# A change to a kernel

A Trainium2 kernel in raw Bass. Each change is traced through the code before it is run; then its result is given, and at the end why.

## The inputs

The reference program's inputs, by name, type and shape:

~~~text
L0_attn_x: float32 [8, 256, 128]
L0_attn_W_Q: float32 [128, 128]
L0_attn_W_K: float32 [128, 128]
L0_attn_W_V: float32 [128, 128]
L0_attn_W_O: float32 [128, 128]
L0_ffn_shared_gate: float32 [256, 128]
L0_ffn_shared_up: float32 [256, 128]
L0_ffn_shared_down: float32 [128, 256]
L0_ffn_gate_w: float32 [8, 128, 256]
L0_ffn_up_w: float32 [8, 128, 256]
L0_ffn_down_w: float32 [8, 256, 128]
L0_ffn_router_w: float32 [8, 128]
L0_ffn_routing_bias: float32 [8]
~~~

## The kernel

This version passes the check below. Parts that the changes do not touch are left out, as marked.

~~~python
import concourse.bass as bass
from concourse import mybir
from contextlib import ExitStack
def attention_moe_kernel(nc, x, w_proj, w_gu, w_dn, r_bias, rope, pick, shapes, out, xs, ys):
    fp32 = mybir.dt.float32
    fr = mybir.dt.float32r
    i32 = mybir.dt.int32
    ALU = mybir.AluOpType
    ACT = mybir.ActivationFunctionType
    AX = mybir.AxisListType
    TOK, D = x.shape
    NE = 8
    NX = NE + 1
    BLK = 512
    NB = TOK // BLK
    T = TOK // 128
    TB = BLK // 128
    SEQ = 256
    HEADS, HD = 16, 8
    SCALE = HD ** -0.5
    EPS = 1e-5
    PV, PO, PR = 512, 640, 768
    WP = w_proj.shape[1]
    TERMS = 3 * HD
    TERMS_MAX = TERMS + 2
    NT = 40
    BATCHES = [0, 4, 4, 2]
    assert sum(BATCHES) * 4 == NT and NT * 128 == xs.shape[0]
    PER = BATCHES[1]
    with ExitStack() as ctx:
        def sb(name, shape, dt=fp32):
            return ctx.enter_context(nc.sbuf_tensor(name, shape, dt))
        def sem(name):
            return ctx.enter_context(nc.semaphore(name))
        xr = sb("xr", [128, T, 128])
# ... lines 36 to 42 left out
        sel = sb("sel", [128, 16, 128], fr)
# ... lines 44 to 47 left out
        qst = sb("qst", [128, 4, BLK], fr)
        kst = sb("kst", [128, 4, BLK], fr)
        mx = sb("mx", [128, 128])
        one = sb("one", [128, 128])
        nmh = sb("nmh", [64, 128], fr)
        nml = sb("nml", [64, 128], fr)
# ... lines 54 to 58 left out
        vh = sb("vh", [128, 2, BLK], fr)
        vl = sb("vl", [128, 2, BLK], fr)
# ... lines 61 to 93 left out
        fin = cn.rearrange("p t n -> p (t n)")
        ident, tri, kone = cst[:, 0:128], cst[:, 128:256], cst[:, 256:257]
        steps, ramp = cst[:, 257:273], cst[0:1, 273:273 + NT]
        sc = ctx.enter_context(nc.psum_tensor("sc", [128, 4, 512], fp32))
        gu_p = ctx.enter_context(nc.psum_tensor("gu_p", [128, 2, 512], fp32))
        acc = ctx.enter_context(nc.psum_tensor("acc", [128, 512], fp32))
        misc = ctx.enter_context(nc.psum_tensor("misc", [128, 512], fp32))
        def sems(names):
            return [sem(n) for n in names.split()]
# ... lines 103 to 109 left out
        rt_ok, lg_ok, en_ok, mask_ok, cnt_ok, pos_ok, te_ok, sent = sems("rt_ok lg_ok en_ok mask_ok cnt_ok pos_ok te_ok sent")
        v_ok, vall_ok = sems("v_ok vall_ok")
        proj_ok, rope_ok, qk_ok, vh_ok, vl_ok = sems("proj_ok rope_ok qk_ok vh_ok vl_ok")
        pick_ok, qst_ok, kst_ok, vaug_ok = sems("pick_ok qst_ok kst_ok vaug_ok")
        a_ok, mx_ok, mt_ok, nmh_ok, nml_ok, mrow_ok = sems("a_ok mx_ok mt_ok nmh_ok nml_ok mrow_ok")
        b_ok, ex_ok, pv_ok, cx_ok, ct_ok, rc_ok, cn_ok = sems("b_ok ex_ok pv_ok cx_ok ct_ok rc_ok cn_ok")
        cnt2_ok, ch_ok, cl_ok, f_ok, ft_ok, o_ok, st_out = sems("cnt2_ok ch_ok cl_ok f_ok ft_ok o_ok st_out")
        g_ok, u_ok, silu_ok, h_ok, down_ok = sems("g_ok u_ok silu_ok h_ok down_ok")
        tx_ok, txh_ok, txl_ok, tg_ok, ts_ok, th_ok = sems("tx_ok txh_ok txl_ok tg_ok ts_ok th_ok")
        tht_ok, tt_ok, tdn_ok, ty_ok = sems("tht_ok tt_ok tdn_ok ty_ok")
# ... lines 120 to 126 left out
        def tok(n):
            return bass.ds(n * BLK, BLK)
        def after(eng, sem_, count):
            if not isinstance(count, int) or count > 0:
                eng.wait_ge(sem_, count)
        def bank_of(w, hb):
            return (4 * w + hb) % 4
        def tiles(n):
            return 4 * BATCHES[n] if isinstance(n, int) else 4 * PER
        def batch0(n):
            return sum(BATCHES[:n]) if isinstance(n, int) else (n - 1) * PER
        def rows_bank(b):
            return gu_p[:, 1, :] if b == 0 else acc[:, :]
        def late(n):
            return isinstance(n, int) and n == NB - 1
        def shared_banks(n, u):
            return (gu_p[:, 0, :], gu_p[:, 1, :]) if late(n) and u == 1 else (acc[:, :], misc[:, :])
        def stored(eng, it, b):
            eng.wait_ge(y_st[b % 2], (batch0(it) // 2 + b // 2 + 1) * 16 if isinstance(it, int) else (it - 1) * 8 * PER + (b // 2 + 1) * 16)
        block = ctx.enter_context(nc.Block())
        @block.sync
        def _(sp):
            for j in range(4):
                sp.dma_start(xr[:, 4 * j:4 * j + 4, :], x_v[:, 4 * j:4 * j + 4, :]).then_inc(ld_x[j], 16)
                if j == 0:
                    sp.dma_start(cst[:, :], shapes).then_inc(ld_c, 16)
            sp.dma_start(rbias[:, :], r_bias.rearrange("(a e) -> a e", a=1).to_broadcast([128, NE])).then_inc(ld_rb, 16)
            sp.dma_start(rope_t[:, :, :], rope).then_inc(ld_rope, 16)
            sp.wait_ge(zero_ok, 1)
            sp.dma_start(xs_v, mx[:, :].rearrange("p (a d) -> p a d", a=1).to_broadcast([128, NT, 128])).then_inc(xs0, 16)
            sp.dma_start(dn[:, :], w_dn).then_inc(ld_dn, 16)
            def load_rows(q, b):
                sp.dma_start(xs_t[:, b % 2, :, :], xs_v[:, bass.ds(q * 4, 4), :]).then_inc(ld_xs[b % 2], 16)
            def store_rows(q, b):
                sp.wait_ge(ty_ok, q + 1)
                sp.dma_start(ys_v[:, bass.ds(q * 4, 4), :], yb[:, b % 2, :].rearrange("p (j d) -> p j d", j=4)).then_inc(y_st[b % 2], 16)
            def body(it, last):
                for b in range(2, tiles(it) // 4):
                    sp.wait_ge(tx_ok, batch0(it) + b - 1)
                    load_rows(batch0(it) + b, b)
                for b in range(tiles(it) // 4):
                    store_rows(batch0(it) + b, b)
                sp.wait_ge(nml_ok, it + 1)
                sp.wait_ge(nmh_ok, it + 1)
                sp.dma_start(qst.bitcast(fp32)[TERMS:TERMS + 97:32, :, :], nmh.bitcast(fp32)[:, :]).then_inc(mrow_ok, 16)
                sp.dma_start(qst.bitcast(fp32)[TERMS + 1:TERMS + 98:32, :, :], nml.bitcast(fp32)[:, :]).then_inc(mrow_ok, 16)
                if not last:
                    if isinstance(it, int):
                        sp.wait_ge(sent, 16 * 2 * T)
                    for b in range(2):
                        load_rows(batch0(it + 1) + b, b)
# ... lines 178 to 217 left out
            def body(it, last):
                if not last:
                    rope_sum(it + 1, 0)
                    low_part(it + 1, 0)
                    rope_sum(it + 1, 1)
                    low_part(it + 1, 1)
                    if isinstance(it, int):
                        for t in range(13, T):
                            send(t)
                    values(it + 1)
# ... lines 228 to 239 left out
        def _(act):
# ... lines 241 to 251 left out
            def gate_up_high(e):
                act.wait_ge(ld_gu[e // 3], 16)
                cols = slice(512 * e, 512 * e + 512)
                act.activation(gu_h[:, cols], gu_raw[:, cols], ACT.Copy).then_inc(guh_ok, 1)
            for e in range(3):
                gate_up_high(e)
            for j in range(4):
                act.wait_ge(xt_ok, j + 1)
                act.activation(xh[:, tok(j)], sc[:, j, :], ACT.Copy).then_inc(xh_ok, 1)
            for e in range(3, 5):
                gate_up_high(e)
            def high_part(n, w):
                act.wait_ge(qk_ok, n * 2 + w + 1)
                act.activation(vh[:, w, :], rot[w][0], ACT.Copy).then_inc(vh_ok, 1)
            def k_rows(n, hb):
                act.wait_ge(pick_ok, n * 8 + 4 + hb + 1)
                act.activation(kst[:, hb, :], sc[:, bank_of(1, hb), :], ACT.Identity, bias=kone).then_inc(kst_ok, 1)
            high_part(0, 0)
            act.wait_ge(lg_ok, 1)
            act.activation(rt[:, 1, :], rt[:, 0, :], ACT.Exp, scale=-1.0).then_inc(en_ok, 1)
            gate_up_high(5)
            gate_up_high(6)
            high_part(0, 1)
            for j in range(4):
                act.wait_ge(v_ok, j + 1)
                act.activation(v_all[:, 4 * j:4 * j + 4, :], sc[:, j, :], ACT.Copy).then_inc(vall_ok, 1)
            for hb in range(4):
                k_rows(0, hb)
            gate_up_high(7)
            gate_up_high(8)
            act.wait_ge(gul_ok, NX)
            def tile_high(it, b):
                q = batch0(it) + b
                act.wait_ge(tx_ok, q + 1)
                if b >= 2:
                    act.wait_ge(tg_ok, (q - 1) * 4)
                act.activation(xth[:, b % 2, :], rows_bank(b), ACT.Copy).then_inc(txh_ok, 1)
            def tile_silu(it, s):
                i = batch0(it) * 4 + s
                act.wait_ge(tg_ok, i + 1)
                if s >= 2:
                    act.wait_ge(th_ok, i - 1)
                act.activation(sg_t[:, s % 2, :], gu_p[:, s % 2, 0:256], ACT.Silu).then_inc(ts_ok, 1)
            def tile_hidden_t(it, s):
                i = batch0(it) * 4 + s
                act.wait_ge(tht_ok, i + 1)
                if s >= 2:
                    act.wait_ge(tdn_ok, i - 1)
                act.activation(htb[:, s % 2, :], acc[:, 0:256], ACT.Copy).then_inc(tt_ok, 1)
            def tile_out(it, b):
                q = batch0(it) + b
                act.wait_ge(tdn_ok, q * 4 + 4)
                if b >= 2:
                    stored(act, it, b - 2)
                else:
                    act.wait_ge(ct_ok, it * 4)
                act.activation(yb[:, b % 2, :], misc[:, :], ACT.Copy).then_inc(ty_ok, 1)
            def silu(it, u):
                act.wait_ge(g_ok, it * 2 + u + 1)
                act.wait_ge(vl_ok, it * 2 + 2)
                act.activation(sg[:, u, :], shared_banks(it, u)[0], ACT.Silu).then_inc(silu_ok, 1)
            def body(it, last):
                n = tiles(it)
                for s in range(n + 2 if n else 0):
                    if s < n:
                        tile_silu(it, s)
                    if 1 <= s <= n:
                        tile_hidden_t(it, s - 1)
                    if s % 4 == 1 and s >= 5:
                        tile_out(it, (s - 5) // 4)
                    if s % 4 == 2 and s // 4 + 1 < n // 4:
                        tile_high(it, s // 4 + 1)
                act.wait_ge(mt_ok, it + 1)
                after(act, mrow_ok, it * 32)
                act.activation(nmh[:, :], sc[0:64, 0, 0:128], ACT.Copy, scale=-1.0).then_inc(nmh_ok, 1)
                silu(it, 0)
                if not last:
                    silu(it, 1)
                for p in range(16):
                    hb, g = p // 4, p % 4
                    act.wait_ge(b_ok, it * 16 + p + 1)
                    after(act, pv_ok, it * 4 + max(hb - 1, 0))
                    act.activation(pt[:, hb % 2, g, :, :], sc[:, 2 * (p % 2):2 * (p % 2) + 2, :], ACT.Exp, scale=SCALE).then_inc(ex_ok, 1)
                if last:
                    silu(it, 1)
                else:
                    tile_high(it + 1, 0)
                act.wait_ge(cnt2_ok, it + 1)
                act.activation(ch[:, :], misc[:, :], ACT.Copy).then_inc(ch_ok, 1)
                if not last:
                    for hb in range(4):
                        k_rows(it + 1, hb)
                act.wait_ge(down_ok, it + 1)
                act.activation(fin, acc[:, :], ACT.Copy).then_inc(f_ok, 1)
            body(0, False)
            with act.Fori(1, NB - 1) as it:
                body(it, False)
            body(NB - 1, True)
        @block.vector
        def _(dve):
            chain = [0]
            def link(ins):
                chain[0] += 1
                ins.then_inc(dve_chain, 1)
                dve.wait_ge(dve_chain, chain[0])
# ... lines 357 to 375 left out
            def rotate(n, w):
# ... lines 377 to 379 left out
                elif not (isinstance(n, int) and n == 0):
                    dve.wait_ge(h_ok, n * 2)
                dve.tensor_tensor(rot[w][0], gu_p[:, 0, :], rope_t[:, 0, :], ALU.mult)
                dve.tensor_tensor(rot[w][1], gu_p[:, 1, :], rope_t[:, 1, :], ALU.mult).then_inc(rope_ok, 1)
            def high_part(n, w):
                dve.wait_ge(qk_ok, n * 2 + w + 1)
                dve.wait_ge(pick_ok, n * 8)
                dve.tensor_copy(vh[:, w, :], rot[w][0]).then_inc(vh_ok, 1)
            def q_rows(n, hb):
                dve.wait_ge(pick_ok, n * 8 + hb + 1)
                dve.tensor_copy(qst[:, hb, :], sc[:, bank_of(0, hb), :]).then_inc(qst_ok, 1)
            te = lambda a: a.rearrange("p (t e) -> p t e", t=T)
            et = lambda a: a.rearrange("p (e t) -> p e t", e=NE)
            per_t = lambda a: a.rearrange("p e t -> p t e")
# ... lines 394 to 409 left out
            link(last_c)
            link(dve.tensor_reduce(te(rt[:, 0, :]), cmp_.rearrange("p f t e -> p t e f"), AX.X, ALU.add))
            dve.tensor_scalar(per_t(et(rt[:, 1, :])), te(rt[:, 0, :]), 2.5, None, ALU.is_lt).then_inc(mask_ok, 1)
            for hb in range(4):
                q_rows(0, hb)
            dve.wait_ge(mask_ok, 1)
            link(dve.tensor_tensor(per_t(et(rt[:, 2, :])), per_t(et(rt[:, 1, :])), prob, ALU.mult))
            link(dve.tensor_reduce(small[:, 0, :], per_t(et(rt[:, 2, :])), AX.X, ALU.add))
# ... lines 418 to 453 left out
            def tile_low(it, b):
                dve.wait_ge(txh_ok, batch0(it) + b + 1)
                dve.tensor_tensor(xtl[:, b % 2, :], rows_bank(b), xth.bitcast(fp32)[:, b % 2, :], ALU.subtract).then_inc(txl_ok, 1)
# ... lines 457 to 462 left out
            def hidden(it, u):
                dve.wait_ge(silu_ok, it * 2 + u + 1)
                dve.wait_ge(u_ok, it * 2 + u + 1)
                dve.tensor_tensor(hid[:, u, :], shared_banks(it, u)[1], sg[:, u, :], ALU.mult).then_inc(h_ok, 1)
            def maxima(it, a):
                dve.wait_ge(a_ok, it * 16 + a + 1)
                dve.tensor_reduce(mx[:, 4 * a:4 * a + 4], sc[:, 2 * (a % 2):2 * (a % 2) + 2, :].rearrange("p b (q k) -> p (b q) k", q=2),
                                  AX.X, ALU.max).then_inc(mx_ok, 1)
            def body(it, last):
                n = tiles(it)
                for s in range(16):
                    if s < n:
                        tile_hidden(it, s)
                    if s == 0:
                        if isinstance(it, int) and it == 0:
                            dve.wait_ge(xs0, 16)
                        after(dve, mt_ok, it)
                    maxima(it, s)
                    if s < n and s % 4 == 2 and s // 4 + 1 < n // 4:
                        tile_low(it, s // 4 + 1)
                dve.wait_ge(nmh_ok, it + 1)
                dve.scalar_tensor_tensor(out=nml[:, :], in0=sc[0:64, 0, 0:128], scalar=-1.0, in1=nmh.bitcast(fp32)[:, :],
                                         op0=ALU.mult, op1=ALU.subtract).then_inc(nml_ok, 1)
                hidden(it, 0)
                if not last:
                    hidden(it, 1)
                    rotate(it + 1, 0)
                    high_part(it + 1, 0)
                    rotate(it + 1, 1)
                    high_part(it + 1, 1)
                if n:
                    stored(dve, it, n // 4 - 2)
                    stored(dve, it, n // 4 - 1)
                for hb in range(4):
                    dve.wait_ge(pv_ok, it * 4 + hb + 1)
                    after(dve, ct_ok, it * 4)
                    dve.tensor_copy(cx[:, hb, :], (acc, misc)[hb % 2][:, :]).then_inc(cx_ok, 1)
                    if last and hb > 0:
                        combine(hb - 1)
                if last:
                    hidden(it, 1)
                else:
                    tile_low(it + 1, 0)
                after(dve, ft_ok, it)
                for t in range(TB):
                    dve.wait_ge(ct_ok, it * 4 + t + 1)
                    by_head = sc[:, t, :].rearrange("p (b g c) -> p b g c", g=4, c=32)
                    dve.reciprocal(rc[:, t, :].rearrange("p (b g) -> p b g", g=4), by_head[:, :, :, HD]).then_inc(rc_ok, 1)
                    dve.wait_ge(rc_ok, it * 4 + t + 1)
                    dve.tensor_tensor(cn[:, t, :].rearrange("p (g b d) -> p b g d", g=4, b=4), by_head[:, :, :, 0:HD],
                                      rc[:, t, :].rearrange("p (b g a) -> p b g a", g=4, a=1).to_broadcast([128, 4, 4, HD]),
                                      ALU.mult).then_inc(cn_ok, 1)
                dve.wait_ge(ch_ok, it + 1)
                dve.tensor_tensor(cl[:, :], misc[:, :], ch.bitcast(fp32)[:, :], ALU.subtract).then_inc(cl_ok, 1)
                if not last:
                    for hb in range(4):
                        q_rows(it + 1, hb)
                dve.wait_ge(ft_ok, it + 1)
                mine = xr[:, bass.ds(it * TB, TB), :]
                dve.tensor_tensor(mine, misc[:, :].rearrange("p (t d) -> p t d", t=TB), mine, ALU.add).then_inc(o_ok, 1)
            def combine(n):
                dve.wait_ge(got[n], 16 * 2 * TB)
                dve.wait_ge(o_ok, n + 1)
                for s in range(2):
                    for t in range(n * TB, n * TB + TB):
                        last_s = dve.scalar_tensor_tensor(out=xr[:, t, :], in0=y_got[:, s, t, :], scalar=w_tok[:, s, t:t + 1],
                                                          in1=xr[:, t, :], op0=ALU.mult, op1=ALU.add)
                    if s == 0:
                        link(last_s)
                last_s.then_inc(sum_ok, 1)
            body(0, False)
            with dve.Fori(1, NB - 1) as it:
                body(it, False)
            body(NB - 1, True)
            combine(NB - 1)
        @block.tensor
        def _(pe):
            def three(dst, lhs_h, lhs_l, rhs_h, rhs_l, start=True, stop=True):
                pe.matmul(dst, lhs_h, rhs_h, start=start, stop=False)
                pe.matmul(dst, lhs_h, rhs_l, start=False, stop=False)
                return pe.matmul(dst, lhs_l, rhs_h, start=False, stop=stop)
            def wp(c, n=128):
                return wp_h[:, c:c + n], wp_l[:, c:c + n]
            def project(n, w):
                for s in range(2):
                    last = three(gu_p[:, s, :], *wp((2 * w + s) * 128), xh[:, tok(n)], xl[:, tok(n)])
                last.then_inc(proj_ok, 1)
            def pick_rows(n):
                for w in range(2):
                    pe.wait_ge(vl_ok, n * 2 + w + 1)
                    for hb in range(4):
                        if w == 1:
                            pe.wait_ge(qst_ok, n * 4 + hb + 1)
                        dst = sc[:, bank_of(w, hb), :]
                        pe.matmul(dst, sel[:, 8 * w + hb, :], vh[:, w, :], start=True, stop=False)
                        pe.matmul(dst, sel[:, 8 * w + 4 + hb, :], vl[:, w, :], start=False, stop=True).then_inc(pick_ok, 1)
            pe.wait_ge(ld_c, 16)
            for j in range(4):
                for t in range(4 * j, 4 * j + 4):
# ... lines 562 to 581 left out
            pe.matmul(misc[:, 0:128], tri, rt[:, 1, :], start=True, stop=True)
            pe.matmul(misc[:, 128:256], one[:, :], rt[:, 1, :], start=True, stop=True).then_inc(cnt_ok, 1)
            pe.wait_ge(vall_ok, 4)
            pe.wait_ge(sel_ok, 1)
            pick_rows(0)
            pe.wait_ge(ld_dn, 16)
            pe.wait_ge(gul_ok, NX)
            pe.wait_ge(te_ok, 1)
            pe.wait_ge(pos_ok, 1)
            def gate_up(it, u):
                gate, up = shared_banks(it, u)
                if u == 1 and not late(it):
                    pe.wait_ge(silu_ok, it * 2 + 1)
                elif u == 0 and tiles(it):
                    pe.wait_ge(tt_ok, batch0(it) * 4 + tiles(it))
                three(gate, gu_h[:, u * 128:u * 128 + 128], gu_l[:, u * 128:u * 128 + 128],
                      xh[:, tok(it)], xl[:, tok(it)]).then_inc(g_ok, 1)
                if u == 1 and not late(it):
                    pe.wait_ge(h_ok, it * 2 + 1)
                elif u == 0 and tiles(it):
                    pe.wait_ge(ty_ok, batch0(it) + tiles(it) // 4)
                elif u == 0:
                    pe.wait_ge(pos_ok, 1)
                o = 256 + u * 128
                three(up, gu_h[:, o:o + 128], gu_l[:, o:o + 128],
                      xh[:, tok(it)], xl[:, tok(it)]).then_inc(u_ok, 1)
            def down(it, u):
                pe.wait_ge(h_ok, it * 2 + u + 1)
                pe.matmul(acc[:, :], dn[:, u * 128:u * 128 + 128], hid[:, u, :], start=(u == 0), stop=False)
            def tile_rows(it, b):
                q = batch0(it) + b
                pe.wait_ge(ld_xs[b % 2], (q // 2 + 1) * 16 if isinstance(it, int) else (it - 1) * 8 * PER + (b // 2 + 1) * 16)
                if b == 0:
                    pe.wait_ge(rope_ok, it * 2 + 2)
                else:
                    pe.wait_ge(tt_ok, batch0(it) * 4 + 4 * b - 2)
                for j in range(4):
                    last = pe.transpose(rows_bank(b)[:, j * 128:j * 128 + 128], xs_t[:, b % 2, j, :], ident)
                last.then_inc(tx_ok, 1)
# ... lines 621 to 623 left out
            def tile_gate_up(it, s):
                i, b, j = batch0(it) * 4 + s, s // 4, s % 4
                e = experts[s] = expert(it, s)
                if j == 0:
                    pe.wait_ge(txl_ok, batch0(it) + b + 1)
                if s < 2:
                    pe.wait_ge(txl_ok, batch0(it) + 1)
                else:
                    pe.wait_ge(th_ok, i - 1)
                cols = bass.ds(e * 512, 512)
                three(gu_p[:, s % 2, :], xth[:, b % 2, j * 128:j * 128 + 128], xtl[:, b % 2, j * 128:j * 128 + 128],
                      gu_h[:, cols], gu_l[:, cols]).then_inc(tg_ok, 1)
            def tile_turn(it, s):
                i = batch0(it) * 4 + s
                pe.wait_ge(th_ok, i + 1)
                if s == 0:
                    pe.wait_ge(f_ok, it)
                elif s % 4 == 2 and s // 4 + 1 < tiles(it) // 4:
                    pe.wait_ge(txl_ok, batch0(it) + (s + 2) // 4 + 1)
                else:
                    pe.wait_ge(tt_ok, i)
                for c in range(2):
                    last = pe.transpose(acc[:, c * 128:c * 128 + 128], h_t[:, s % 2, c * 128:c * 128 + 128], ident)
                last.then_inc(tht_ok, 1)
            def tile_down(it, s):
# ... lines 649 to 653 left out
                elif j == 0:
                    pe.wait_ge(ty_ok, batch0(it) + b)
                for c in range(2):
                    last = pe.matmul(misc[:, j * 128:j * 128 + 128], htb[:, s % 2, c * 128:c * 128 + 128],
                                     dn[:, bass.ds(e * 256 + c * 128, 128)], start=(c == 0), stop=(c == 1))
                last.then_inc(tdn_ok, 1)
            def scores(it, a):
                g, hb = a // 4, a % 4
                if a >= 2:
                    pe.wait_ge(mx_ok, it * 16 + a - 1)
                rows = slice(32 * g, 32 * g + TERMS)
                for b in range(2):
                    for qt in range(2):
                        q0 = b * SEQ + qt * 128
                        last = pe.matmul(sc[:, 2 * (a % 2) + b, qt * SEQ:qt * SEQ + SEQ], qst[rows, hb, q0:q0 + 128],
                                         kst[rows, hb, b * SEQ:b * SEQ + SEQ], start=True, stop=True)
                last.then_inc(a_ok, 1)
            def scores_t(it, p):
                hb, g = p // 4, p % 4
                if p >= 2:
                    pe.wait_ge(ex_ok, it * 16 + p - 1)
                rows = slice(32 * g, 32 * g + TERMS_MAX)
                for b in range(2):
                    for kt in range(2):
                        k0 = b * SEQ + kt * 128
                        last = pe.matmul(sc[:, 2 * (p % 2) + b, kt * SEQ:kt * SEQ + SEQ], kst[rows, hb, k0:k0 + 128],
                                         qst[rows, hb, b * SEQ:b * SEQ + SEQ], start=True, stop=True)
                last.then_inc(b_ok, 1)
            def context(it, hb, b, kt):
                bank = (acc, misc)[hb % 2]
                if (b, kt) == (0, 0):
                    pe.wait_ge(ex_ok, it * 16 + 4 * hb + 4)
                    context_bank(it, hb)
                for g in range(4):
                    last = pe.matmul(bank[32 * g:32 * g + 32, b * SEQ:b * SEQ + SEQ], v_aug[:, 2 * b + kt, 4 * g + hb, :],
                                     pt[:, hb % 2, g, b, kt * SEQ:kt * SEQ + SEQ], start=(kt == 0), stop=(kt == 1))
                if (b, kt) == (1, 1):
                    last.then_inc(pv_ok, 1)
            def context_bank(it, hb):
                if hb == 0:
                    pe.wait_ge(vaug_ok, it + 1)
                    pe.wait_ge(silu_ok, it * 2 + (1 if late(it) else 2))
                elif hb == 1:
                    pe.wait_ge(h_ok, it * 2 + (1 if late(it) else 2))
                else:
                    pe.wait_ge(cx_ok, it * 4 + hb - 1)
            def body(it, last_block):
                n = tiles(it)
                pe.wait_ge(qst_ok, it * 4 + 4)
                pe.wait_ge(kst_ok, it * 4 + 4)
                for s in range(18):
                    if s < n:
                        tile_gate_up(it, s)
                    if s < 16:
                        scores(it, s)
                    if s == 16:
                        pe.wait_ge(mx_ok, it * 16 + 16)
                        pe.transpose(sc[:, 0, 0:128], mx[:, :], ident).then_inc(mt_ok, 1)
                    if 1 <= s <= n:
                        tile_turn(it, s - 1)
                    if 2 <= s <= n + 1:
                        tile_down(it, s - 2)
                    if s < n and s % 4 == 2 and s // 4 + 1 < n // 4:
                        tile_rows(it, s // 4 + 1)
                gate_up(it, 0)
                if not last_block:
                    gate_up(it, 1)
                pe.wait_ge(mrow_ok, it * 32 + 32)
                pe.wait_ge(nml_ok, it + 1)
                for p in range(16):
                    scores_t(it, p)
                    if p == 1:
                        if n:
                            pe.wait_ge(th_ok, batch0(it) * 4 + n)
                        if last_block:
                            gate_up(it, 1)
                        else:
                            project(it + 1, 0)
                    if p == 2 and not last_block:
                        pe.wait_ge(rope_ok, (it + 1) * 2 + 1)
                        project(it + 1, 1)
                    if p >= 4:
                        context(it, p // 4 - 1, p // 2 % 2, p % 2)
                for b in range(2):
                    for kt in range(2):
                        context(it, 3, b, kt)
                pe.wait_ge(cx_ok, it * 4 + 3)
                down(it, 0)
                if not last_block:
                    down(it, 1)
                if not last_block:
                    tile_rows(it + 1, 0)
                pe.wait_ge(cx_ok, it * 4 + 4)
                for t in range(TB):
                    for hb in range(4):
                        last = pe.transpose(sc[:, t, hb * 128:hb * 128 + 128], cx[:, hb, t * 128:t * 128 + 128], ident)
                    last.then_inc(ct_ok, 1)
                for t in range(TB):
                    pe.wait_ge(cn_ok, it * 4 + t + 1)
                    last = pe.transpose(misc[:, t * 128:t * 128 + 128], cn[:, t, :], ident)
                last.then_inc(cnt2_ok, 1)
                if not last_block:
                    pick_rows(it + 1)
                pe.wait_ge(cl_ok, it + 1)
                if last_block:
                    down(it, 1)
                three(acc[:, :], *wp(PO), ch[:, :], cl[:, :], start=False).then_inc(down_ok, 1)
                pe.wait_ge(f_ok, it + 1)
                for t in range(TB):
                    last = pe.transpose(misc[:, t * 128:t * 128 + 128], fin[:, t * 128:t * 128 + 128], ident)
                last.then_inc(ft_ok, 1)
            body(0, False)
            with pe.Fori(1, NB - 1) as it:
                body(it, False)
            body(NB - 1, True)
def _rope_tables():
    import numpy as np
    hd, seq = 8, 256
    inv = (1.0 / np.float32(10000.0) ** (np.arange(0, hd, 2, dtype=np.float32) / np.float32(hd))).astype(np.float32)
    ang = np.outer(np.arange(seq, dtype=np.float32), inv).astype(np.float32)
    cos, sin = np.cos(ang), np.sin(ang)
    table = np.zeros((128, 2, 512), np.float32)
    for e in range(128):
        i = (e % hd) // 2
        table[e, 0] = np.tile(cos[:, i], 2)
        table[e, 1] = np.tile(sin[:, i], 2) * (1.0 if e % 2 else -1.0)
    return table
# ... lines 781 to 785 left out
        for hb in range(4):
# ... lines 787 to 794 left out
def kernel(**inputs):
# ... lines 796 to 806 left out
    down = np.concatenate([g["shared_down"].T[None], g["down_w"]], axis=0)
    w_dn = down.reshape(9, 2, 128, 128).transpose(2, 0, 1, 3).reshape(128, -1)
    pick, ones = _row_picks()
    arrays = {
        "in_x": g["x"].reshape(2048, 128), "in_w_proj": w_proj, "in_w_gu": w_gu, "in_w_dn": w_dn,
        "in_r_bias": g["routing_bias"], "in_rope": _rope_tables(), "in_pick": pick,
        "in_shapes": np.concatenate([np.eye(128), np.triu(np.ones((128, 128)), 1), ones,
                                     np.tile(128.0 * np.arange(16), (128, 1)),
                                     np.tile(np.arange(40.0), (128, 1))], axis=1).astype(np.float32),
# ... lines 816 to 818 left out
    args = [nc.dram_tensor(n, a.shape, _mybir.dt.from_np(a.dtype), kind="ExternalInput").ap() for n, a in arrays.items()]
    out = nc.dram_tensor("out_0", (2048, 128), _mybir.dt.float32, kind="ExternalOutput").ap()
    xs, ys = (nc.dram_tensor(n, (40 * 128, 128), _mybir.dt.float32).ap() for n in ("sorted_rows", "sorted_results"))
# ... lines 822 to 825 left out
~~~

## The check

Each version is built for the chip and then run in the instruction-level simulator with its race detector on. The run must end, and the outputs must be finite and agree with the reference within bounds. A version can fail by a data race, a semaphore race, a deadlock, NaN or inf, wrong values, a read of memory that it has not written, or a refusal by the build. The simulator fills memory that was never written with NaN and refuses most reads of bytes that still belong to an earlier tile.

## Change 1, to the kernel above

~~~diff
--- before.py
+++ after.py
@@ -110,8 +110,9 @@
         rt_ok, lg_ok, en_ok, mask_ok, cnt_ok, pos_ok, te_ok, sent = sems("rt_ok lg_ok en_ok mask_ok cnt_ok pos_ok te_ok sent")
         v_ok, vall_ok = sems("v_ok vall_ok")
         proj_ok, rope_ok, qk_ok, vh_ok, vl_ok = sems("proj_ok rope_ok qk_ok vh_ok vl_ok")
-        pick_ok, qst_ok, kst_ok, vaug_ok = sems("pick_ok qst_ok kst_ok vaug_ok")
-        a_ok, mx_ok, mt_ok, nmh_ok, nml_ok, mrow_ok = sems("a_ok mx_ok mt_ok nmh_ok nml_ok mrow_ok")
+        pick_ok, qst_ok, kst_a, kst_d, vaug_ok = sems("pick_ok qst_ok kst_a kst_d vaug_ok")
+        a_ok, mx_ok, mt_ok, nmh_ok, nml_ok = sems("a_ok mx_ok mt_ok nmh_ok nml_ok")
+        mrow = [sem(f"mrow{i}") for i in range(2)]
         b_ok, ex_ok, pv_ok, cx_ok, ct_ok, rc_ok, cn_ok = sems("b_ok ex_ok pv_ok cx_ok ct_ok rc_ok cn_ok")
         cnt2_ok, ch_ok, cl_ok, f_ok, ft_ok, o_ok, st_out = sems("cnt2_ok ch_ok cl_ok f_ok ft_ok o_ok st_out")
         g_ok, u_ok, silu_ok, h_ok, down_ok = sems("g_ok u_ok silu_ok h_ok down_ok")
@@ -129,8 +130,8 @@
         def after(eng, sem_, count):
             if not isinstance(count, int) or count > 0:
                 eng.wait_ge(sem_, count)
-        def bank_of(w, hb):
-            return (4 * w + hb) % 4
+        def pick_bank(w, hb):
+            return sc[:, hb, :] if w else gu_p[:, hb % 2, :]
         def tiles(n):
             return 4 * BATCHES[n] if isinstance(n, int) else 4 * PER
         def batch0(n):
@@ -140,7 +141,7 @@
         def late(n):
             return isinstance(n, int) and n == NB - 1
         def shared_banks(n, u):
-            return (gu_p[:, 0, :], gu_p[:, 1, :]) if late(n) and u == 1 else (acc[:, :], misc[:, :])
+            return (acc[:, :], misc[:, :]) if u == 1 and not late(n) else (gu_p[:, 0, :], gu_p[:, 1, :])
         def stored(eng, it, b):
             eng.wait_ge(y_st[b % 2], (batch0(it) // 2 + b // 2 + 1) * 16 if isinstance(it, int) else (it - 1) * 8 * PER + (b // 2 + 1) * 16)
         block = ctx.enter_context(nc.Block())
@@ -160,16 +161,26 @@
             def store_rows(q, b):
                 sp.wait_ge(ty_ok, q + 1)
                 sp.dma_start(ys_v[:, bass.ds(q * 4, 4), :], yb[:, b % 2, :].rearrange("p (j d) -> p j d", j=4)).then_inc(y_st[b % 2], 16)
+            def maxima_rows(it, half):
+                sp.wait_ge(nmh_ok, it * 2 + half + 1)
+                sp.wait_ge(nml_ok, it * 2 + half + 1)
+                for hb in (2 * half, 2 * half + 1):
+                    for k, part in enumerate((nmh, nml)):
+                        sp.dma_start(qst.bitcast(fp32)[TERMS + k:TERMS + k + 97:32, hb, :],
+                                     part.bitcast(fp32)[16 * hb:16 * hb + 16, :]).then_inc(mrow[half], 16)
             def body(it, last):
-                for b in range(2, tiles(it) // 4):
+                n = tiles(it) // 4
+                for b in range(2, n):
                     sp.wait_ge(tx_ok, batch0(it) + b - 1)
                     load_rows(batch0(it) + b, b)
-                for b in range(tiles(it) // 4):
+                    if b == 2:
+                        store_rows(batch0(it), 0)
+                        maxima_rows(it, 0)
+                if n <= 2:
+                    maxima_rows(it, 0)
+                for b in range(1 if n > 2 else 0, n):
                     store_rows(batch0(it) + b, b)
-                sp.wait_ge(nml_ok, it + 1)
-                sp.wait_ge(nmh_ok, it + 1)
-                sp.dma_start(qst.bitcast(fp32)[TERMS:TERMS + 97:32, :, :], nmh.bitcast(fp32)[:, :]).then_inc(mrow_ok, 16)
-                sp.dma_start(qst.bitcast(fp32)[TERMS + 1:TERMS + 98:32, :, :], nml.bitcast(fp32)[:, :]).then_inc(mrow_ok, 16)
+                maxima_rows(it, 1)
                 if not last:
                     if isinstance(it, int):
                         sp.wait_ge(sent, 16 * 2 * T)
@@ -263,9 +274,12 @@
             def high_part(n, w):
                 act.wait_ge(qk_ok, n * 2 + w + 1)
                 act.activation(vh[:, w, :], rot[w][0], ACT.Copy).then_inc(vh_ok, 1)
+            def q_rows(n, hb):
+                act.wait_ge(pick_ok, n * 8 + hb + 1)
+                act.activation(qst[:, hb, :], pick_bank(0, hb), ACT.Copy).then_inc(qst_ok, 1)
             def k_rows(n, hb):
                 act.wait_ge(pick_ok, n * 8 + 4 + hb + 1)
-                act.activation(kst[:, hb, :], sc[:, bank_of(1, hb), :], ACT.Identity, bias=kone).then_inc(kst_ok, 1)
+                act.activation(kst[:, hb, :], pick_bank(1, hb), ACT.Identity, bias=kone).then_inc(kst_a, 1)
             high_part(0, 0)
             act.wait_ge(lg_ok, 1)
             act.activation(rt[:, 1, :], rt[:, 0, :], ACT.Exp, scale=-1.0).then_inc(en_ok, 1)
@@ -276,6 +290,8 @@
                 act.wait_ge(v_ok, j + 1)
                 act.activation(v_all[:, 4 * j:4 * j + 4, :], sc[:, j, :], ACT.Copy).then_inc(vall_ok, 1)
             for hb in range(4):
+                q_rows(0, hb)
+            for hb in range(2):
                 k_rows(0, hb)
             gate_up_high(7)
             gate_up_high(8)
@@ -310,21 +326,27 @@
                 act.wait_ge(g_ok, it * 2 + u + 1)
                 act.wait_ge(vl_ok, it * 2 + 2)
                 act.activation(sg[:, u, :], shared_banks(it, u)[0], ACT.Silu).then_inc(silu_ok, 1)
+            def negate_high(it, half):
+                act.wait_ge(mt_ok, it * 2 + half + 1)
+                after(act, mrow[half], it * 64)
+                rows = slice(32 * half, 32 * half + 32)
+                act.activation(nmh[rows, :], sc[rows, 2, 0:128], ACT.Copy, scale=-1.0).then_inc(nmh_ok, 1)
             def body(it, last):
                 n = tiles(it)
-                for s in range(n + 2 if n else 0):
+                for s in range(18):
                     if s < n:
                         tile_silu(it, s)
                     if 1 <= s <= n:
                         tile_hidden_t(it, s - 1)
-                    if s % 4 == 1 and s >= 5:
+                    if 5 <= s <= n + 1 and s % 4 == 1:
                         tile_out(it, (s - 5) // 4)
-                    if s % 4 == 2 and s // 4 + 1 < n // 4:
+                    if s < n and s % 4 == 2 and s // 4 + 1 < n // 4:
                         tile_high(it, s // 4 + 1)
-                act.wait_ge(mt_ok, it + 1)
-                after(act, mrow_ok, it * 32)
-                act.activation(nmh[:, :], sc[0:64, 0, 0:128], ACT.Copy, scale=-1.0).then_inc(nmh_ok, 1)
-                silu(it, 0)
+                    if s == 8:
+                        negate_high(it, 0)
+                    if s == 16:
+                        silu(it, 0)
+                negate_high(it, 1)
                 if not last:
                     silu(it, 1)
                 for p in range(16):
@@ -335,13 +357,16 @@
                 if last:
                     silu(it, 1)
                 else:
+                    for hb in range(4):
+                        q_rows(it + 1, hb)
                     tile_high(it + 1, 0)
                 act.wait_ge(cnt2_ok, it + 1)
                 act.activation(ch[:, :], misc[:, :], ACT.Copy).then_inc(ch_ok, 1)
                 if not last:
-                    for hb in range(4):
+                    for hb in range(2):
                         k_rows(it + 1, hb)
                 act.wait_ge(down_ok, it + 1)
+                after(act, ft_ok, it)
                 act.activation(fin, acc[:, :], ACT.Copy).then_inc(f_ok, 1)
             body(0, False)
             with act.Fori(1, NB - 1) as it:
@@ -385,9 +410,9 @@
                 dve.wait_ge(qk_ok, n * 2 + w + 1)
                 dve.wait_ge(pick_ok, n * 8)
                 dve.tensor_copy(vh[:, w, :], rot[w][0]).then_inc(vh_ok, 1)
-            def q_rows(n, hb):
-                dve.wait_ge(pick_ok, n * 8 + hb + 1)
-                dve.tensor_copy(qst[:, hb, :], sc[:, bank_of(0, hb), :]).then_inc(qst_ok, 1)
+            def k_rows(n, hb):
+                dve.wait_ge(pick_ok, n * 8 + 4 + hb + 1)
+                dve.tensor_scalar(kst[:, hb, :], pick_bank(1, hb), kone, None, ALU.add).then_inc(kst_d, 1)
             te = lambda a: a.rearrange("p (t e) -> p t e", t=T)
             et = lambda a: a.rearrange("p (e t) -> p e t", e=NE)
             per_t = lambda a: a.rearrange("p e t -> p t e")
@@ -410,8 +435,8 @@
             link(last_c)
             link(dve.tensor_reduce(te(rt[:, 0, :]), cmp_.rearrange("p f t e -> p t e f"), AX.X, ALU.add))
             dve.tensor_scalar(per_t(et(rt[:, 1, :])), te(rt[:, 0, :]), 2.5, None, ALU.is_lt).then_inc(mask_ok, 1)
-            for hb in range(4):
-                q_rows(0, hb)
+            for hb in (2, 3):
+                k_rows(0, hb)
             dve.wait_ge(mask_ok, 1)
             link(dve.tensor_tensor(per_t(et(rt[:, 2, :])), per_t(et(rt[:, 1, :])), prob, ALU.mult))
             link(dve.tensor_reduce(small[:, 0, :], per_t(et(rt[:, 2, :])), AX.X, ALU.add))
@@ -468,6 +493,15 @@
                 dve.wait_ge(a_ok, it * 16 + a + 1)
                 dve.tensor_reduce(mx[:, 4 * a:4 * a + 4], sc[:, 2 * (a % 2):2 * (a % 2) + 2, :].rearrange("p b (q k) -> p (b q) k", q=2),
                                   AX.X, ALU.max).then_inc(mx_ok, 1)
+            def negate_low(it, half):
+                dve.wait_ge(nmh_ok, it * 2 + half + 1)
+                rows = slice(32 * half, 32 * half + 32)
+                dve.scalar_tensor_tensor(out=nml[rows, :], in0=sc[rows, 2, 0:128], scalar=-1.0, in1=nmh.bitcast(fp32)[rows, :],
+                                         op0=ALU.mult, op1=ALU.subtract).then_inc(nml_ok, 1)
+            def finish(it):
+                dve.wait_ge(ft_ok, it + 1)
+                mine = xr[:, bass.ds(it * TB, TB), :]
+                dve.tensor_tensor(mine, misc[:, :].rearrange("p (t d) -> p t d", t=TB), mine, ALU.add).then_inc(o_ok, 1)
             def body(it, last):
                 n = tiles(it)
                 for s in range(16):
@@ -476,13 +510,17 @@
                     if s == 0:
                         if isinstance(it, int) and it == 0:
                             dve.wait_ge(xs0, 16)
-                        after(dve, mt_ok, it)
+                        after(dve, mt_ok, it * 2)
+                    if s == 8:
+                        dve.wait_ge(mt_ok, it * 2 + 1)
                     maxima(it, s)
+                    if s == 8:
+                        negate_low(it, 0)
+                    if s == 0 and n:
+                        finish(it - 1)
                     if s < n and s % 4 == 2 and s // 4 + 1 < n // 4:
                         tile_low(it, s // 4 + 1)
-                dve.wait_ge(nmh_ok, it + 1)
-                dve.scalar_tensor_tensor(out=nml[:, :], in0=sc[0:64, 0, 0:128], scalar=-1.0, in1=nmh.bitcast(fp32)[:, :],
-                                         op0=ALU.mult, op1=ALU.subtract).then_inc(nml_ok, 1)
+                negate_low(it, 1)
                 hidden(it, 0)
                 if not last:
                     hidden(it, 1)
@@ -501,8 +539,6 @@
                         combine(hb - 1)
                 if last:
                     hidden(it, 1)
-                else:
-                    tile_low(it + 1, 0)
                 after(dve, ft_ok, it)
                 for t in range(TB):
                     dve.wait_ge(ct_ok, it * 4 + t + 1)
@@ -512,14 +548,13 @@
                     dve.tensor_tensor(cn[:, t, :].rearrange("p (g b d) -> p b g d", g=4, b=4), by_head[:, :, :, 0:HD],
                                       rc[:, t, :].rearrange("p (b g a) -> p b g a", g=4, a=1).to_broadcast([128, 4, 4, HD]),
                                       ALU.mult).then_inc(cn_ok, 1)
+                if not last:
+                    tile_low(it + 1, 0)
                 dve.wait_ge(ch_ok, it + 1)
                 dve.tensor_tensor(cl[:, :], misc[:, :], ch.bitcast(fp32)[:, :], ALU.subtract).then_inc(cl_ok, 1)
                 if not last:
-                    for hb in range(4):
-                        q_rows(it + 1, hb)
-                dve.wait_ge(ft_ok, it + 1)
-                mine = xr[:, bass.ds(it * TB, TB), :]
-                dve.tensor_tensor(mine, misc[:, :].rearrange("p (t d) -> p t d", t=TB), mine, ALU.add).then_inc(o_ok, 1)
+                    for hb in (2, 3):
+                        k_rows(it + 1, hb)
             def combine(n):
                 dve.wait_ge(got[n], 16 * 2 * TB)
                 dve.wait_ge(o_ok, n + 1)
@@ -534,6 +569,7 @@
             with dve.Fori(1, NB - 1) as it:
                 body(it, False)
             body(NB - 1, True)
+            finish(NB - 1)
             combine(NB - 1)
         @block.tensor
         def _(pe):
@@ -547,15 +583,19 @@
                 for s in range(2):
                     last = three(gu_p[:, s, :], *wp((2 * w + s) * 128), xh[:, tok(n)], xl[:, tok(n)])
                 last.then_inc(proj_ok, 1)
-            def pick_rows(n):
-                for w in range(2):
-                    pe.wait_ge(vl_ok, n * 2 + w + 1)
-                    for hb in range(4):
-                        if w == 1:
-                            pe.wait_ge(qst_ok, n * 4 + hb + 1)
-                        dst = sc[:, bank_of(w, hb), :]
-                        pe.matmul(dst, sel[:, 8 * w + hb, :], vh[:, w, :], start=True, stop=False)
-                        pe.matmul(dst, sel[:, 8 * w + 4 + hb, :], vl[:, w, :], start=False, stop=True).then_inc(pick_ok, 1)
+            def pick_rows(n, w, hb):
+                pe.wait_ge(vl_ok, n * 2 + w + 1)
+                if w == 0 and hb < 2:
+                    pe.wait_ge(rope_ok, n * 2 + 2)
+                elif w == 0:
+                    pe.wait_ge(qst_ok, n * 4 + hb - 1)
+                elif isinstance(n, int) and n == 0:
+                    pe.wait_ge(vall_ok, hb + 1)
+                else:
+                    pe.wait_ge(cn_ok, (n - 1) * 4 + hb + 1)
+                dst = pick_bank(w, hb)
+                pe.matmul(dst, sel[:, 8 * w + hb, :], vh[:, w, :], start=True, stop=False)
+                pe.matmul(dst, sel[:, 8 * w + 4 + hb, :], vl[:, w, :], start=False, stop=True).then_inc(pick_ok, 1)
             pe.wait_ge(ld_c, 16)
             for j in range(4):
                 for t in range(4 * j, 4 * j + 4):
@@ -583,25 +623,28 @@
             pe.matmul(misc[:, 128:256], one[:, :], rt[:, 1, :], start=True, stop=True).then_inc(cnt_ok, 1)
             pe.wait_ge(vall_ok, 4)
             pe.wait_ge(sel_ok, 1)
-            pick_rows(0)
+            for w in range(2):
+                for hb in range(4):
+                    pick_rows(0, w, hb)
             pe.wait_ge(ld_dn, 16)
             pe.wait_ge(gul_ok, NX)
             pe.wait_ge(te_ok, 1)
             pe.wait_ge(pos_ok, 1)
             def gate_up(it, u):
                 gate, up = shared_banks(it, u)
-                if u == 1 and not late(it):
-                    pe.wait_ge(silu_ok, it * 2 + 1)
-                elif u == 0 and tiles(it):
+                if u == 0 and tiles(it):
+                    pe.wait_ge(th_ok, batch0(it) * 4 + tiles(it))
+                elif u == 1 and late(it):
+                    pe.wait_ge(h_ok, it * 2 + 1)
+                elif u == 1 and tiles(it):
                     pe.wait_ge(tt_ok, batch0(it) * 4 + tiles(it))
                 three(gate, gu_h[:, u * 128:u * 128 + 128], gu_l[:, u * 128:u * 128 + 128],
                       xh[:, tok(it)], xl[:, tok(it)]).then_inc(g_ok, 1)
                 if u == 1 and not late(it):
-                    pe.wait_ge(h_ok, it * 2 + 1)
-                elif u == 0 and tiles(it):
-                    pe.wait_ge(ty_ok, batch0(it) + tiles(it) // 4)
-                elif u == 0:
-                    pe.wait_ge(pos_ok, 1)
+                    if tiles(it):
+                        pe.wait_ge(ty_ok, batch0(it) + tiles(it) // 4)
+                    else:
+                        pe.wait_ge(pos_ok, 1)
                 o = 256 + u * 128
                 three(up, gu_h[:, o:o + 128], gu_l[:, o:o + 128],
                       xh[:, tok(it)], xl[:, tok(it)]).then_inc(u_ok, 1)
@@ -612,7 +655,7 @@
                 q = batch0(it) + b
                 pe.wait_ge(ld_xs[b % 2], (q // 2 + 1) * 16 if isinstance(it, int) else (it - 1) * 8 * PER + (b // 2 + 1) * 16)
                 if b == 0:
-                    pe.wait_ge(rope_ok, it * 2 + 2)
+                    pe.wait_ge(qst_ok, it * 4 + 4)
                 else:
                     pe.wait_ge(tt_ok, batch0(it) * 4 + 4 * b - 2)
                 for j in range(4):
@@ -658,7 +701,14 @@
                                      dn[:, bass.ds(e * 256 + c * 128, 128)], start=(c == 0), stop=(c == 1))
                 last.then_inc(tdn_ok, 1)
             def scores(it, a):
-                g, hb = a // 4, a % 4
+                g, hb = a % 4, a // 4
+                if a == 0:
+                    pe.wait_ge(qst_ok, it * 4 + 4)
+                    pe.wait_ge(kst_a, it * 2 + 2)
+                if a == 8:
+                    pe.wait_ge(kst_d, it * 2 + 2)
+                if a == 9:
+                    pe.wait_ge(nml_ok, it * 2 + 1)
                 if a >= 2:
                     pe.wait_ge(mx_ok, it * 16 + a - 1)
                 rows = slice(32 * g, 32 * g + TERMS)
@@ -670,6 +720,12 @@
                 last.then_inc(a_ok, 1)
             def scores_t(it, p):
                 hb, g = p // 4, p % 4
+                if p % 8 == 0:
+                    pe.wait_ge(mrow[p // 8], it * 64 + 64)
+                if p == 0:
+                    pe.wait_ge(mx_ok, it * 16 + 16)
+                if p == 1:
+                    pe.wait_ge(nml_ok, it * 2 + 2)
                 if p >= 2:
                     pe.wait_ge(ex_ok, it * 16 + p - 1)
                 rows = slice(32 * g, 32 * g + TERMS_MAX)
@@ -697,75 +753,84 @@
                     pe.wait_ge(h_ok, it * 2 + (1 if late(it) else 2))
                 else:
                     pe.wait_ge(cx_ok, it * 4 + hb - 1)
+            def turn_maxima(it, half):
+                pe.wait_ge(mx_ok, it * 16 + 8 * half + 8)
+                pe.transpose(sc[:, 2, 0:128], mx[:, :], ident).then_inc(mt_ok, 1)
+            def finish(it):
+                pe.wait_ge(f_ok, it + 1)
+                for t in range(TB):
+                    last = pe.transpose(misc[:, t * 128:t * 128 + 128], fin[:, t * 128:t * 128 + 128], ident)
+                last.then_inc(ft_ok, 1)
             def body(it, last_block):
                 n = tiles(it)
-                pe.wait_ge(qst_ok, it * 4 + 4)
-                pe.wait_ge(kst_ok, it * 4 + 4)
                 for s in range(18):
                     if s < n:
                         tile_gate_up(it, s)
                     if s < 16:
                         scores(it, s)
-                    if s == 16:
-                        pe.wait_ge(mx_ok, it * 16 + 16)
-                        pe.transpose(sc[:, 0, 0:128], mx[:, :], ident).then_inc(mt_ok, 1)
+                    if s == 0 and n:
+                        finish(it - 1)
+                    if s == 8:
+                        turn_maxima(it, 0)
                     if 1 <= s <= n:
                         tile_turn(it, s - 1)
                     if 2 <= s <= n + 1:
                         tile_down(it, s - 2)
                     if s < n and s % 4 == 2 and s // 4 + 1 < n // 4:
                         tile_rows(it, s // 4 + 1)
-                gate_up(it, 0)
+                    if s == 16:
+                        gate_up(it, 0)
+                turn_maxima(it, 1)
                 if not last_block:
                     gate_up(it, 1)
-                pe.wait_ge(mrow_ok, it * 32 + 32)
-                pe.wait_ge(nml_ok, it + 1)
                 for p in range(16):
                     scores_t(it, p)
                     if p == 1:
-                        if n:
-                            pe.wait_ge(th_ok, batch0(it) * 4 + n)
                         if last_block:
                             gate_up(it, 1)
                         else:
+                            pe.wait_ge(h_ok, it * 2 + 1)
                             project(it + 1, 0)
                     if p == 2 and not last_block:
                         pe.wait_ge(rope_ok, (it + 1) * 2 + 1)
                         project(it + 1, 1)
                     if p >= 4:
                         context(it, p // 4 - 1, p // 2 % 2, p % 2)
+                if not last_block:
+                    pick_rows(it + 1, 0, 0)
+                    pick_rows(it + 1, 0, 1)
                 for b in range(2):
                     for kt in range(2):
                         context(it, 3, b, kt)
-                pe.wait_ge(cx_ok, it * 4 + 3)
-                down(it, 0)
                 if not last_block:
-                    down(it, 1)
-                if not last_block:
-                    tile_rows(it + 1, 0)
+                    pick_rows(it + 1, 0, 2)
                 pe.wait_ge(cx_ok, it * 4 + 4)
                 for t in range(TB):
                     for hb in range(4):
                         last = pe.transpose(sc[:, t, hb * 128:hb * 128 + 128], cx[:, hb, t * 128:t * 128 + 128], ident)
                     last.then_inc(ct_ok, 1)
+                if not last_block:
+                    pick_rows(it + 1, 0, 3)
+                down(it, 0)
+                if not last_block:
+                    down(it, 1)
                 for t in range(TB):
                     pe.wait_ge(cn_ok, it * 4 + t + 1)
                     last = pe.transpose(misc[:, t * 128:t * 128 + 128], cn[:, t, :], ident)
                 last.then_inc(cnt2_ok, 1)
-                if not last_block:
-                    pick_rows(it + 1)
-                pe.wait_ge(cl_ok, it + 1)
                 if last_block:
                     down(it, 1)
+                else:
+                    tile_rows(it + 1, 0)
+                    for hb in range(4):
+                        pick_rows(it + 1, 1, hb)
+                pe.wait_ge(cl_ok, it + 1)
                 three(acc[:, :], *wp(PO), ch[:, :], cl[:, :], start=False).then_inc(down_ok, 1)
-                pe.wait_ge(f_ok, it + 1)
-                for t in range(TB):
-                    last = pe.transpose(misc[:, t * 128:t * 128 + 128], fin[:, t * 128:t * 128 + 128], ident)
-                last.then_inc(ft_ok, 1)
             body(0, False)
             with pe.Fori(1, NB - 1) as it:
                 body(it, False)
             body(NB - 1, True)
+            finish(NB - 1)
 def _rope_tables():
     import numpy as np
     hd, seq = 8, 256
~~~

### Trace

1. The diff, in order.
 - Semaphores: `kst_ok` splits into `kst_a` and `kst_d`; `mrow_ok` becomes `mrow[0..1]`.
 - `pick_bank`: q picks land in `gu_p` banks 0/1, k picks in `sc` bank hb. `shared_banks`: u=0 moves to `gu_p`.
 - SP: qst rows TERMS and TERMS+1 are written per hb, in two halves, between stores.
 - ACT: takes q_rows, k_rows for hb 0,1, `negate_high` per half; silu(it,0) moves to s=16; fin gains an `ft_ok` wait.
 - DVE: takes k_rows for hb 2,3, `negate_low`, and a delayed `finish`; `tile_low(it+1,0)` moves after cn.
 - PE: `pick_rows` per (w,hb) with new waits; `gate_up` waits; `scores` order is g=a%4, hb=a//4; `scores_t` waits; `turn_maxima` into `sc` bank 2; `finish` delayed; down, picks and tile_rows reordered.

2. Row mapping of the maxima. a = 4*hb+g, and mx columns are 4a..4a+3, so after the transpose hb owns partitions 16hb..16hb+15, ordered g, b, qt. `part[16*hb:16*hb+16]` goes to 4 partitions x 512 of `qst[..., hb, :]`: 2048 elements each side, in order g, (b,qt), q. Partitions 24,56,88,120 for k=0 and 25,57,89,121 for k=1. Half 0 holds a=0..7, partitions 0..31. The mapping agrees.

3. `mrow` counts: two hb times two parts times 16 = 64 per half per block. `scores_t` waits `it*64+64` at p=0 and p=8; ACT waits `it*64` before rewriting nmh. These are full totals, and no next-block increment can come early, since nmh_ok gates it. DVE's nml write follows nmh_ok, so it inherits the wait.

4. `turn_maxima(it,0)` reads all of mx while DVE could be writing columns 32..35. DVE has `if s == 8: dve.wait_ge(mt_ok, it * 2 + 1)` before maxima(8). Bank 2 was last used by scores(7), and the transpose waits mx_ok it*16+8. scores(9) rewrites bank 2 only after `nml_ok` it*2+1. For half 1, scores_t(1) waits nml_ok it*2+2. Closed on both halves.

5. Could the s=8 exchange deadlock? PE: tile_gate_up(8), scores(8), turn_maxima, tile_turn(7). ACT: tile_silu(8), tile_hidden_t(7), tile_high not at 8, negate_high. DVE: tile_hidden(8), wait mt_ok, maxima(8), negate_low. Each wait is met by an earlier step of another queue. SP at b=2: load, store 0 (tile_out(0) at ACT s=5), maxima_rows(0), then load b=3, needed by PE at s=10. It runs through.

6. `gu_p` picks. hb 0,1 wait rope_ok n*2+2; hb=2 waits qst_ok n*4+1 (q_rows 0 has left bank 0); hb=3 waits n*4+2. tile_rows(n,0) waits qst_ok n*4+4 before writing bank 1. `gate_up(it,0)` waits th_ok over all tiles; project waits h_ok it*2+1. All `gu_p` reuse is covered.

7. End of a block. PE issues picks 0,1, context 3, pick 2, waits cx_ok, ct transposes, pick 3, down, waits cn, tile_rows, k picks. ACT runs q_rows 0..3, tile_high, ch, k_rows 0,1, fin. DVE runs cn, tile_low, cl, k_rows 2,3. tile_low needs tile_rows, which needs cn_ok, issued before it. No cycle. k picks wait cn_ok (n-1)*4+hb+1 before overwriting `sc` bank hb, which fits. `finish(it-1)` writes misc after cl_ok was waited; the first lines of tile_down, which must hold off misc until the add, are left out.

8. The new k readers. ACT reads `sc` banks 0,1 and increments kst_a; DVE reads banks 2,3: `dve.tensor_scalar(kst[:, hb, :], pick_bank(1, hb), kone, None, ALU.add).then_inc(kst_d, 1)` for hb 2,3. The operand is legal: VectorE reads PSUM, one tensor input there, with a [128,1] fp32 scalar. kone was loaded before PE's picks, through ld_c.

9. Who next writes `sc` banks 2,3? `scores(it, a)` writes banks `2 * (a % 2) + b`, so a=1 writes banks 2 and 3. Does a=1 wait on DVE's reads?
 - a=0 waits qst_ok it*4+4 and kst_a it*2+2, both ACT counts.
 - kst_d is waited only at a==8, for the kst operand of hb 2.
 - mx_ok is waited only at a>=2.
 The old body waited `kst_ok` it*4+4 for all four banks before any score; that wait is gone for two of them.

10. Test for another ordering, block it=1 (tiles 16). PE after the k picks: cl_ok 1, where cl is before k_rows on DVE. Then tile_gate_up(1,0): txl_ok 1, where tile_low(1,0) is also before k_rows on DVE. scores(0): qst_ok 8, kst_a 4, from ACT. `finish(0)`: f_ok 1, from ACT, after down_ok from PE. tile_gate_up(1,1): s<2, so txl_ok 1 again. Then scores(1,1) writes `sc` banks 2,3. tile_turn(0), the first wait on th_ok, comes after scores(1) in the same trip. ACT's k_rows, fin and q_rows wait on pick_ok, down_ok and cnt2_ok, none from DVE's k_rows. So DVE's reads of banks 2,3 (k_rows(1,2), k_rows(1,3)) are ordered after the picks but nothing orders PE's scores(1,1) after them.

11. Block 0: PE waits pos_ok and te_ok before body(0); their producing lines are left out, so this block is not judged. Blocks 1 and 2 (the Fori) and block 3 have the gap as printed: in block 3 the waits before scores(1) are again txl_ok, qst_ok, kst_a, f_ok. A timing lead of PE work between does not order the engines. The Trainium skill's PSUM page says a TensorE write and a VectorE access to one bank and quadrant at once is a collision that the hardware does not arbitrate.

12. Remaining places. fin aliases cn: DVE waits ft_ok it before cn, and ACT waits ft_ok it before fin. qst and kst rewrites follow b_ok through ACT's exps, and pv_ok through DVE's cx copies. `gate_up(it,1)` waits tt_ok and ty_ok for acc and misc. combine(2) has o_ok 3 from finish(2) at s=0 of the last block. The prologue's order for low_part and values is left out.

13. Weighing. The one printed fault is scores(it,1) writing `sc` banks 2,3 with no wait on kst_d while DVE's k_rows may still read them, from block 1 on. No deadlock or semaphore miscount was found. The forecast is that the race detector reports an unordered PSUM read and write.

Verdict before the run: it fails with a data race (chance of passing: 8 in 100).

### Result

The version failed with a data race.

~~~text
PsumBankConflict: PSUM bank conflict (core 0): PE WRITE(sc) and the earlier DVE READ(sc) both use PSUM bank 2, partitions 0-31, and nothing orders them: the earlier instruction is DVE instruction #155 and engine PE is only synchronized with DVE instructions through #154.
Prior Instruction I-1317 : DVE TensorScalarPtr wait:S[pick_ok]>=15 out=[dt.float32r@kst_set+1024:[[2048, 128], [1, 512]]] in=[dt.float32@sc_set+1024:[[2048, 128], [1, 512]], dt.float32@cst_set+256:[[313, 128], [1, 1]]] op0=AluOpType.add reverse0=False op1=AluOpType.bypass reverse1=False apply_transpose=False is_tensor_scalar_addr=False is_scalar_tensor_tensor=False is_tensor_tensor_scan=False negate_second_output=False  update:S[kst_d]++1
Current Instruction I-2375 :  PE Matmult out=[dt.float32@sc_set+1024:[[2048, 128], [1, 256]]] in=[dt.float32r@kst_set+65536:[[2048, 24], [1, 256]], dt.float32r@qst_set+65536:[[2048, 24], [1, 128]]] start_tensor_calc=True stop_tensor_calc=True tile_size=(32, 128) tile_position=(32, 0) 
~~~

## Trying a fix

Steps 9 and 10 found this: `pick_ok>=15` is DVE's `k_rows(1, 2)`, and the PE write at `tile_position=(32, 0)` into bank 2 is `scores(1, 1)`. The repair here puts the `kst_d` wait before a=1; that covers bank 3 and the later a==8 operands too.

~~~diff
--- before.py
+++ after.py
@@ -706,5 +706,5 @@
                     pe.wait_ge(qst_ok, it * 4 + 4)
                     pe.wait_ge(kst_a, it * 2 + 2)
-                if a == 8:
+                if a == 1:
                     pe.wait_ge(kst_d, it * 2 + 2)
                 if a == 9:
~~~

At a=1 the PE now waits until both `kst_d` increments of the block have come, so banks 2 and 3 are read before they are rewritten. The count stays `it * 2 + 2`. No deadlock should follow: DVE's `k_rows` need only the key picks, which PE issues before any score. The remaining risk is a second fault that the first one hid, perhaps around the delayed `finish` or a left-out wait. Chance of passing: 86 in 100.

The patched version passed the check.

The pass confirms that the `kst_d` wait at a=1 is enough in the simulator; the patched version was not run on a chip. The patch cures the fault. It gives up only the overlap of score 1 with DVE's `k_rows`: from score 2 on, the PE already waits on `mx_ok`, which DVE raises after its `k_rows` of the block. "which PE issues before any score" holds within one block: block 1's picks follow block 0's scores. "need only the key picks" leaves out that `k_rows(it + 1, hb)` queues behind `cl`.

## Why change 1 failed

A PE write to a PSUM bank needs an ordering after another engine's earlier read of that bank in the same 32-partition quadrant; the message reports that nothing ordered these two. In the passing kernel `pe.wait_ge(kst_ok, it * 4 + 4)` stood before every score of the block and covered all four banks.

The Trainium skill's PSUM page says the hardware does not arbitrate such a collision, so on a chip an overlap of the two could raise the collision error and give wrong data (not run).

The trace in hindsight. The forecast was right, and steps 9 and 10 decided it.



Steps 7, 11 and 12 mark left-out lines: `tile_down`, the producers of te_ok and pos_ok, and the prologue. The pass of the patched version settles the doubts of steps 7 and 12 for the simulator. It does not settle step 11's doubt about block 0, because the patch adds the `kst_d` wait there too.

To carry over. When PSUM evacuation is split between two engines and their shared semaphore is split too, find the first write to each bank the new engine reads and check that the writer is ordered after that read there, by that engine's count or by another wait that implies it, and not only where the copied operand is used.
